# A change to a kernel

A Trainium2 kernel in Tile for eight cores. Each change is traced through the code before it is run; then its result is given, and at the end why.

## The inputs

From the reference program:

~~~python
kernel_name = 'mk_adj_resnorm_d2_adj_r2_dcb7cd'
~~~

The reference program's inputs, by name, type and shape, before any split over the cores:

~~~text
x: bfloat16 [64, 128, 256]
adj: bfloat16 [64, 128, 128]
nodemask: bfloat16 [64, 128]
L0_gnn_Wqk: bfloat16 [256, 512]
L0_gnn_Wv: bfloat16 [256, 256]
L1_gnn_W1: bfloat16 [512, 256]
L1_gnn_b1: bfloat16 [512]
L1_gnn_gamma: bfloat16 [512]
L1_gnn_beta: bfloat16 [512]
L1_gnn_W2: bfloat16 [256, 512]
L1_gnn_b2: bfloat16 [256]
~~~

## The kernel

This version passes the check below.

~~~python
from contextlib import ExitStack
import concourse.bass as bass
import concourse.tile as tile
from concourse import mybir
from concourse.libnrt import PhysicalAddress, get_dma_mask_from_physical, logical_to_physical_core_id
F32 = mybir.dt.float32
BF16 = mybir.dt.bfloat16
OP = mybir.AluOpType
AF = mybir.ActivationFunctionType
ENG = mybir.EngineType
AX = mybir.AxisListType
NB = 8
N = 128
D = 256
HD = 512
EPS = 1e-5
GROUPS = [(0, 2), (2, 2), (4, 2), (6, 2)]
PIECES = [(b, 1) for b in range(NB)]
E0 = 2 if GROUPS[0][1] == 2 else 3
E1 = E0 + 2
XT = [(0, E0), (E0, 2), (E1, NB - E1)]
XT_OF = {b + j: i for i, (b, n) in enumerate(XT) for j in range(n)}
NG = len(GROUPS)
NBANK = 7
POOL_TS, POOL_TT = 500, 650
SPLIT = [0, NG - 1]
SENDS = [tuple(range(b, b + n)) for b, n in GROUPS]
PE_COL = 0.52
COPY_COST = {("DVE", "pb"): (64, 0.52), ("DVE", "pf"): (64, 1.05), ("ACT", "pb"): (51, 0.833), ("ACT", "pf"): (51, 0.833)}
ENGINES = ("PE", "ACT", "DVE", "POOL")
ORDER = [
    0, 82, 88, 6, 97, 10, 12, 92, 148, 22, 18, 108, 157, 102, 86, 472, 153, 106, 122, 126, 160, 130, 481, 477, 166,
    411, 718, 170, 484, 406, 724, 723, 1030, 172, 494, 728, 412, 733, 416, 178, 421, 119, 490, 744, 24, 181, 426,
    115, 738, 496, 758, 430, 1036, 742, 762, 432, 200, 502, 755, 186, 446, 505, 766, 190, 768, 450, 30, 192, 34, 38,
    773, 510, 454, 1040, 67, 198, 514, 456, 1045, 218, 524, 461, 443, 206, 516, 751, 784, 222, 439, 522, 210, 44,
    1035, 793, 530, 789, 1096, 226, 214, 542, 229, 796, 534, 233, 132, 1101, 140, 238, 40, 806, 137, 247, 802, 1105,
    538, 546, 808, 75, 49, 464, 1056, 1108, 814, 53, 243, 146, 776, 817, 550, 1118, 71, 252, 553, 248, 822, 836,
    1114, 557, 261, 826, 562, 470, 257, 1120, 571, 828, 565, 1050, 1126, 264, 834, 79, 1070, 1054, 1129, 854, 572,
    576, 269, 842, 284, 1063, 581, 858, 275, 1148, 585, 846, 277, 1134, 608, 1067, 862, 297, 850, 1074, 58, 283, 865,
    588, 1078, 289, 1138, 62, 869, 1140, 613, 295, 302, 304, 874, 312, 782, 621, 1146, 879, 601, 882, 308, 1154,
    1080, 593, 888, 627, 884, 1166, 321, 316, 897, 326, 599, 1086, 893, 628, 330, 1170, 1088, 333, 920, 617, 1158,
    607, 337, 1174, 645, 900, 1162, 346, 1177, 925, 342, 632, 360, 1181, 933, 1094, 931, 348, 913, 650, 1186, 366,
    1191, 640, 905, 654, 354, 657, 1195, 636, 370, 358, 661, 938, 373, 670, 1355, 389, 1196, 1200, 377, 940, 919,
    666, 393, 684, 1205, 382, 1209, 398, 672, 386, 911, 401, 1212, 690, 957, 1359, 678, 944, 1232, 1225, 694, 682,
    962, 697, 966, 1218, 1231, 948, 969, 701, 973, 706, 1245, 952, 1223, 978, 709, 1251, 984, 982, 713, 1238, 996,
    1363, 990, 1241, 1252, 1002, 1269, 994, 1006, 1256, 1009, 1260, 1274, 1013, 1278, 1018, 1264, 1281, 1026, 1285,
    1021, 1290, 1294, 1367, 1296, 1308, 1302, 1314, 1306, 1318, 1321, 1337, 1325, 1341, 1330, 1346, 1334, 1349, 1371,
]
BANKS = [
    0, 2, 0, 6, 1, 0, 1, 5, 1, 1, 1, 6, 5, 5, 3, 3, 0, 1, 0, 1, 4, 5, 5, 3, 2, 2, 2, 1, 4, 5, 4, 3, 4, 3, 4, 3, 0, 3,
    3, 1, 4, 4, 4, 6, 4, 6, 4, 2, 2, 0, 2, 0, 4, 0, 2, 2, 2, 2, 2, 6, 6, 6, 1, 1, 3, 1, 3, 1,
]
FILL = {3: 4, 63: 1, 118: 2, 121: 4, 186: 1, 314: 4, 324: 4}
class Bank:
    def __init__(self, g):
        self.phys = None
class Op:
    def __init__(self, alts, banks):
        self.fns, self.banks = {a[0]: a[2] for a in alts}, banks
class Graph:
    def __init__(self):
        self.ops = []
    def load(self, t):
        return None
    def add(self, g, alts, deps=(), banks=()):
        self.ops.append(Op(alts, list(banks)))
        return self.ops[-1]
    def program(self):
        seen = []
        for op in self.ops:
            for b in op.banks:
                if b.phys is None:
                    b.phys = BANKS[len(seen)]
                    seen.append(b)
        return [(FILL.get(k // 4, 0), self.ops[k // 4].fns[ENGINES[k % 4]]) for k in ORDER]
def input_shard_spec():
    b = ("core_a", "core_b", "hbm")
    return {"x": (b, None, None), "adj": (b, None, None), "nodemask": (b, None)}
def kernel(tc, ins, outs):
    nc = tc.nc
    out = outs[0]
    x, adj, mask = ins["x"], ins["adj"], ins["nodemask"]
    Wqk, Wv = ins["L0_gnn_Wqk"], ins["L0_gnn_Wv"]
    W1, b1 = ins["L1_gnn_W1"], ins["L1_gnn_b1"]
    gam, bet = ins["L1_gnn_gamma"], ins["L1_gnn_beta"]
    W2, b2 = ins["L1_gnn_W2"], ins["L1_gnn_b2"]
    with (
        tc.tile_pool(name="const", bufs=1) as cp,
        tc.tile_pool(name="work", bufs=1) as wp,
        tc.tile_pool(name="ps", bufs=1, space=bass.MemoryType.PSUM) as pp,
    ):
        phys = [pp.tile([128, 512], F32, name=f"bank{i}") for i in range(NBANK)]
        def bf(bank):
            return phys[bank.phys][:].bitcast(BF16)
        def ff(bank):
            return phys[bank.phys][:]
        xs = wp.tile([128, NB, D], BF16, name="xs")
        adjs = wp.tile([128, NB, N], BF16, name="adjs")
        wv = cp.tile([128, 2, D], BF16, name="wv")
        wqkT = cp.tile([128, 4, D], BF16, name="wqkT")
        w1T = cp.tile([128, 2, HD], BF16, name="w1T")
        w2T = cp.tile([128, 4, D], BF16, name="w2T")
        xTs = [cp.tile([128, 2, n * N], BF16, name=f"xT{b}") for b, n in XT]
        rows = cp.tile([16, 128], BF16, name="rows")
        rows2 = cp.tile([12, 128], BF16, name="rows2")
        maskb = cp.tile([128, NB * N], BF16, name="maskb")
        b2r = cp.tile([128, D], BF16, name="b2r")
        nc.vector.memset(b2r[:], 0.0)
        def load_x(e, p0, p1):
            e.dma_start(out=xs[:, p0:p1, :], in_=x[p0:p1].rearrange("b n d -> n b d"))
        def load_xT(p0, p1):
            nc.sync.dma_start_transpose(out=xTs[XT_OF[p0]][:], in_=x[p0:p1].rearrange("b n d -> (b n) d"))
        def load_adj(e, p0, p1):
            e.dma_start(out=adjs[:, p0:p1, :], in_=adj[p0:p1].rearrange("b c e -> c b e"))
        nc.sync.dma_start_transpose(out=wqkT[:], in_=Wqk[:, :])
        load_xT(0, E0)
        load_xT(E0, E1)
        nc.sync.dma_start(out=rows2[8:12, :], in_=b1[:].rearrange("(k p) -> k p", p=128))
        nc.sync.dma_start(out=rows2[0:4, :], in_=gam[:].rearrange("(k p) -> k p", p=128))
        nc.sync.dma_start(out=rows2[4:8, :], in_=bet[:].rearrange("(k p) -> k p", p=128))
        nc.sync.dma_start_transpose(out=w1T[:], in_=W1[:, :])
        nc.sync.dma_start_transpose(out=w2T[:], in_=W2[:, :])
        load_xT(E1, NB)
        nc.sync.dma_start(out=b2r[0:1, :], in_=b2[:].unsqueeze(0))
        load_adj(nc.scalar, 0, E0)
        nc.scalar.dma_start(out=rows[8:16, :], in_=mask[:, :])
        nc.scalar.dma_start(out=rows[0:8, :], in_=adj[:, 0, :])
        nc.scalar.preload_act_table_set("natural_log_exp_and_others")
        def const(shape, dt, name):
            return cp.tile(shape, dt, name=name)
        identf = const([128, 128], F32, "identf")
        ident = const([128, 128], BF16, "ident")
        ident2 = const([128, 128], BF16, "ident2")
        onec = const([128, 1], BF16, "onec")
        epsc = const([128, 1], F32, "epsc")
        erow = const([128, 128], BF16, "erow")
        wz = const([128, 512], BF16, "wz")
        cols = const([128, 28], F32, "cols")
        colsb = const([128, 16], BF16, "colsb")
        gb = const([128, 4, 2], BF16, "gb")
        g1s = const([128, D], F32, "g1s")
        w2f = const([128, 4, D], F32, "w2f")
        bvecb = const([128, D], BF16, "bvecb")
        mm = const([128, 2, D], BF16, "mm")
        w2g = const([128, 4, D], BF16, "w2g")
        es = [const([128, 128], F32, f"e{i}") for i in range(NG)]
        dgs = [const([128, GROUPS[i][1]], F32, f"dg{i}") for i in range(NG)]
        gaths = [wp.tile([128, 7, pn, D], BF16, name=f"gath{i}") for i, (_, pn) in enumerate(PIECES)]
        obufs = [wp.tile([128, pn, D], BF16, name=f"obuf{i}") for i, (_, pn) in enumerate(PIECES)]
        oslot = {p0 + j: obufs[i][:, j, :] for i, (p0, pn) in enumerate(PIECES) for j in range(pn)}
        def constants():
            nc.vector.memset(wz[:], 0.0)
            nc.gpsimd.memset(identf[:], 0.0)
            nc.gpsimd.affine_select(
                out=identf[:], in_=identf[:], compare_op=OP.not_equal, fill=1.0,
                base=0, pattern=[[-1, 128]], channel_multiplier=1,
            )
            nc.vector.tensor_copy(ident[:], identf[:])
            nc.vector.tensor_scalar(ident2[:], identf[:], 2.0, None, OP.mult)
            nc.vector.memset(onec[:], 1.0)
            nc.vector.memset(erow[:], 0.0)
            nc.vector.memset(erow[0:1, :], 1.0)
            nc.vector.memset(epsc[:], EPS)
            for i in range(NG):
                nc.vector.memset(es[i][:], 0.0)
                nc.vector.memset(dgs[i][:], 0.0)
        gr = Graph()
        add = gr.add
        V, A, P, T = nc.vector, nc.scalar, nc.gpsimd, nc.tensor
        def copy_alts(dst, src, n, kind="pf", scale=None, ptr=0, engines=("DVE", "ACT")):
            alts = []
            for e in engines:
                f, c = COPY_COST[e, kind]
                cost = f + c * n + (60 if e == "DVE" else 93) * ptr
                def fn(e=e):
                    if e == "ACT":
                        A.activation(dst(), src(), AF.Copy, **({} if scale is None else {"scale": scale}))
                    elif scale is None:
                        V.tensor_copy(dst(), src())
                    else:
                        V.tensor_scalar(dst(), src(), scale, None, OP.mult)
                alts.append((e, cost, fn))
            return alts
        def pe(cols_, fn, n=1):
            return [("PE", max(cols_ * PE_COL, 25 * n), fn)]
        def dve(cost, fn):
            return [("DVE", cost, fn)]
        def act(cost, fn):
            return [("ACT", cost, fn)]
        L = {k: gr.load(t) for k, t in dict(
            ident=1000, wqkT=3140, adj0=3450 + 182 * (E0 - 2), mask=3900, wv=3850, xT0=4300 + 224 * (E0 - 2), row0=4720, x0=4700, maskb=5500, xT1=5950,
            adj1=7050, rows2=8250, x1=8250, w1T=9150, w2T=10050, xT2=10950, b2=10950, late=12000).items()}
        x_at = [L["x0"] if b + n <= E0 else L["x1"] for b, n in GROUPS]
        adj_at = [L["adj0"] if b + n <= E0 else L["adj1"] for b, n in GROUPS]
        bm = Bank(0)
        def m_fn():
            mv = ff(bm).rearrange("p (k d) -> p k d", k=2)
            for k in range(2):
                for a in range(2):
                    T.matmul(mv[:, k, :], wqkT[:, a, k * 128:(k + 1) * 128], wqkT[:, 2 + a, :], start=(a == 0), stop=(a == 1))
        o = add(0, pe(1024, m_fn), [L["wqkT"]], [bm])
        mm_r = [add(0, copy_alts(lambda k=k: mm[:, k, :], lambda k=k: ff(bm)[:, k * D:(k + 1) * D], D, "pf", scale=1.0 / 16.0), [o], [bm]) for k in range(2)]
        bc = Bank(0)
        o = add(0, pe(480, lambda: T.transpose(bf(bc)[:, 0:16], rows[:], ident[0:16, 0:16])), [L["ident"], L["mask"], L["row0"]], [bc])
        cols_r = add(0, dve(80, lambda: V.tensor_copy(cols[:, 0:16], bf(bc)[:, 0:16])), [o], [bc])
        colsb_r = add(0, dve(80, lambda: V.tensor_copy(colsb[:], bf(bc)[:, 0:16])), [o], [bc])
        maskb_r = [L["maskb"]] * NG
        b2k = Bank(0)
        o = add(0, pe(480, lambda: T.transpose(bf(b2k)[:, 0:12], rows2[:], ident[0:12, 0:12])), [L["ident"], L["rows2"]], [b2k])
        cols2_r = add(0, dve(80, lambda: V.tensor_copy(cols[:, 16:28], bf(b2k)[:, 0:12])), [o], [b2k])
        gb_r = [add(0, dve(80, lambda: V.tensor_scalar(gb[:, :, 0], bf(b2k)[:, 0:4], 1.0 / HD, None, OP.mult)), [o], [b2k]),
                add(0, dve(80, lambda: V.tensor_copy(gb[:, :, 1], bf(b2k)[:, 4:8])), [o], [b2k])]
        w1_r, w2_r = [L["w1T"]], [L["w2T"]]
        bgm = Bank(0)
        def bcast_fn(c):
            q = ff(bgm)[:, c * D:(c + 1) * D]
            for h in range(4):
                T.matmul(q, gb[:, h, c:c + 1].to_broadcast([128, 128]), w2T[:, h, :], start=(h == 0), stop=(h == 3))
        og, ob = [add(0, pe(1024, lambda c=c: bcast_fn(c)), w2_r + [gb_r[c]], [bgm]) for c in range(2)]
        bvec_r = add(0, copy_alts(lambda: bvecb[:], lambda: ff(bgm)[:, D:2 * D], D), [ob], [bgm])
        g1_r = add(0, copy_alts(lambda: g1s[:], lambda: ff(bgm)[:, 0:D], D), [og], [bgm])
        w2g_r = []
        for h in range(4):
            if h < 2:
                w2g_r.append(add(0, dve(335, lambda h=h: V.scalar_tensor_tensor(w2g[:, h, :], w2T[:, h, :], cols[:, 16 + h:17 + h], g1s[:], OP.mult, OP.subtract)), [cols2_r, w2_r[0], g1_r]))
            else:
                o = add(0, [
                    ("POOL", 450, lambda h=h: P.tensor_scalar(w2f[:, h, :], w2T[:, h, :], cols[:, 16 + h:17 + h], 0.0, OP.mult, OP.add)),
                    ("ACT", 330, lambda h=h: A.activation(w2f[:, h, :], w2T[:, h, :], AF.Copy, scale=cols[:, 16 + h:17 + h])),
                ], [cols2_r, w2_r[0]])
                w2g_r.append(add(0, [
                    ("POOL", 680, lambda h=h: P.tensor_tensor(w2g[:, h, :], w2f[:, h, :], g1s[:], OP.subtract)),
                    ("DVE", 335, lambda h=h: V.tensor_tensor(w2g[:, h, :], w2f[:, h, :], g1s[:], OP.subtract)),
                ], [o, g1_r]))
        def rstd_ops(g, var, deps, name, n=None):
            n = n or GROUPS[g][1]
            ln = wp.tile([128, n], F32, name=f"{name}_ln{g}")
            r = wp.tile([128, n], F32, name=f"{name}{g}")
            o = add(g, act(188, lambda: A.activation(ln[:], var, AF.Ln, bias=epsc[:])), deps)
            o = add(g, act(95, lambda: A.activation(r[:], ln[:], AF.Exp, scale=-0.5)), [o])
            return r, o
        def group(g):
            b0, G = GROUPS[g]
            GN = G * N
            gs = slice(b0, b0 + G)
            js = [slice(j * 128, (j + 1) * 128) for j in range(G)]
            J = range(G)
            def wt(shape, dt, name):
                return wp.tile(shape, dt, name=f"{name}_{g}")
            def flat(t):
                return t.rearrange("p a b -> p (a b)")
            H = wt([128, G, N], BF16, "H")
            adjf = adjs[:, gs, :].rearrange("p b e -> p (b e)")
            h_r = add(g, dve(64 + 0.277 * GN, lambda: V.tensor_scalar(flat(H[:]), adjf, 0.0, None, OP.not_equal)), [adj_at[g]])
            adjm = wt([128, G, N], BF16, "adjm")
            mslice = maskb[:, b0 * N:(b0 + G) * N]
            adjm_r = add(g, [("DVE", 60 + 0.55 * GN, lambda: V.tensor_tensor(flat(adjm[:]), adjf, mslice, OP.mult)),
                             ("POOL", 143 + 1.88 * GN, lambda: P.tensor_tensor(flat(adjm[:]), adjf, mslice, OP.mult))], [adj_at[g], maskb_r[g]])
            xi = XT_OF[b0]
            x0 = (b0 - XT[xi][0]) * N
            xT, xT_r = xTs[xi][:, :, x0:x0 + GN], L[f"xT{xi}"]
            bh, bcd = Bank(g), Bank(g)
            def hT_fn():
                for j in J:
                    T.transpose(bf(bh)[:, js[j]], H[:, j, :], ident[:])
            def cnt_fn():
                for j in J:
                    T.matmul(ff(bcd)[:, j:j + 1], H[:, j, :], onec[:], start=True, stop=True)
            o = add(g, pe(GN, hT_fn), [h_r, L["ident"]], [bh])
            oc = add(g, pe(2, cnt_fn, 2), [h_r], [bcd])
            HT = wt([128, G, N], BF16, "HT")
            ht_r = add(g, copy_alts(lambda: flat(HT[:]), lambda: bf(bh)[:, 0:GN], GN, "pb"), [o], [bh])
            cs, ber = wt([128, G], F32, "cs"), wt([128, G], F32, "ber")
            o = add(g, dve(67, lambda: V.tensor_scalar(cs[:], ff(bcd)[:, 0:G], 1.0, None, OP.max)), [oc], [bcd])
            ber_r = add(g, dve(81, lambda: V.reciprocal(ber[:], cs[:])), [o])
            def deg_fn():
                for j in J:
                    T.matmul(ff(bcd)[:, 8 + j:9 + j], HT[:, j, :], colsb[:, b0 + j:b0 + j + 1], start=True, stop=True)
            od = add(g, pe(2, deg_fn, 2), [ht_r, colsb_r, oc], [bcd])
            BHT = wt([128, G, N], BF16, "BHT")
            bht_r = []
            for j in J:
                bht_r.append(add(g, [
                    ("DVE", 163, lambda j=j: V.tensor_scalar(BHT[:, j, :], HT[:, j, :], ber[:, j:j + 1], None, OP.mult)),
                    ("POOL", 339, lambda j=j: P.tensor_scalar(BHT[:, j, :], HT[:, j, :], ber[:, j:j + 1], 0.0, OP.mult, OP.add)),
                    ("ACT", 293, lambda j=j: A.activation(BHT[:, j, :], HT[:, j, :], AF.Copy, scale=ber[:, j:j + 1])),
                ], [ht_r, ber_r]))
            dm, dr, dn = wt([128, G], F32, "dm"), wt([128, G], F32, "dr"), wt([128, G], BF16, "dn")
            o = add(g, dve(67, lambda: V.tensor_scalar(dm[:], ff(bcd)[:, 8:8 + G], 1e-37, None, OP.max)), [od], [bcd])
            o = add(g, dve(81, lambda: V.reciprocal(dr[:], dm[:])), [o])
            o = add(g, dve(71, lambda: V.scalar_tensor_tensor(dn[:], ff(bcd)[:, 8:8 + G], 0.0, dr[:], OP.is_gt, OP.mult)), [o], [bcd])
            bdn, bs = Bank(g), Bank(g)
            def dn_fn():
                for j in J:
                    T.transpose(bf(bdn)[:, js[j]], dn[:, j:j + 1].to_broadcast([128, 128]), ident[:])
            o = add(g, pe(GN, dn_fn), [o], [bdn])
            dnb = wt([128, GN], BF16, "dnb")
            dnb_r = add(g, copy_alts(lambda: dnb[:], lambda: bf(bdn)[:, 0:GN], GN, "pb"), [o], [bdn])
            def s_fn():
                for j in J:
                    T.matmul(ff(bs)[:, js[j]], BHT[:, j, :], HT[:, j, :], start=True, stop=True)
            o = add(g, pe(GN, s_fn), bht_r + [ht_r], [bs])
            PT = wt([128, GN], BF16, "PT")
            pt_r = add(g, dve(67 + 1.047 * GN, lambda: V.tensor_tensor(PT[:], ff(bs)[:, 0:GN], dnb[:], OP.mult)), [o, dnb_r], [bs])
            bq = Bank(g)
            def xm_fn():
                for k in range(2):
                    for kk in range(2):
                        T.matmul(ff(bq)[:, k * GN:(k + 1) * GN], mm[:, kk, k * 128:(k + 1) * 128], xT[:, kk, :], start=(kk == 0), stop=(kk == 1))
            o = add(g, pe(4 * GN, xm_fn), mm_r + [xT_r], [bq])
            xMT = wt([128, 2, GN], BF16, "xMT")
            xm_r = [add(g, copy_alts(lambda k=k: xMT[:, k, :], lambda k=k: ff(bq)[:, k * GN:(k + 1) * GN], GN), [o], [bq]) for k in range(2)]
            bt = Bank(g)
            def t_fn():
                for j in J:
                    for k in range(2):
                        T.matmul(ff(bt)[:, js[j]], xMT[:, k, js[j]], xT[:, k, js[j]], start=(k == 0), stop=(k == 1))
            o = add(g, pe(2 * GN, t_fn), xm_r + [xT_r], [bt])
            wcol = wt([128, G], F32, "wcol")
            junk = wt([128, G, N], BF16, "junk")
            w_r = []
            for j in J:
                w_r.append(add(g, dve(263, lambda j=j: V.scalar_tensor_tensor(
                    junk[:, j, :], ff(bt)[:, js[j]], cols[:, 8 + b0 + j:9 + b0 + j], adjm[:, j, :], OP.mult, OP.mult,
                    accum_out=wcol[:, j:j + 1])), [o, adjm_r, cols_r], [bt]))
            bw = Bank(g)
            o = add(g, pe(260, lambda: T.transpose(ff(bw)[0:G, 0:128], wcol[:], identf[:])), w_r + [L["ident"]], [bw])
            nmax, ssum, rs = (wt([G, 1], F32, n) for n in ("nmax", "ssum", "rs"))
            e, dg = es[g], dgs[g]
            o = add(g, dve(198, lambda: V.tensor_reduce(nmax[:], ff(bw)[0:G, 0:128], AX.X, OP.max, negate=True)), [o], [bw])
            oe = add(g, act(344, lambda: A.activation(e[0:G, :], ff(bw)[0:G, 0:128], AF.Exp, bias=nmax[:], accum_out=ssum[:])), [o], [bw])
            o = add(g, dve(75, lambda: V.reciprocal(rs[:], ssum[:])), [oe])
            o = add(g, dve(130, lambda: V.tensor_scalar(dg[0:G, :], identf[0:G, 0:G], rs[:], None, OP.mult)), [o])
            o = add(g, pe(280, lambda: T.matmul(ff(bw)[:, 256:256 + G], e[:], dg[:], start=True, stop=True)), [o, oe], [bw])
            scol = wt([128, G], F32, "scol")
            sc_r = add(g, dve(67, lambda: V.tensor_copy(scol[:], ff(bw)[:, 256:256 + G])), [o], [bw])
            bv = [Bank(g) for j in J]
            def v_fn():
                for j in J:
                    for k in range(2):
                        T.matmul(ff(bv[0])[:, j * D:(j + 1) * D], xT[:, k, js[j]], wv[:, k, :], start=(k == 0), stop=(k == 1))
            ov = add(g, pe(2 * G * D, v_fn), [xT_r, L["wv"], oe], [bv[0]])
            z = wt([128, G, D], BF16, "z")
            st, mv = wt([128, G, 6], F32, "st"), wt([128, G, 2], F32, "mv")
            x1 = wt([128, G, D], BF16, "x1")
            ag = []
            for j in J:
                o = add(g, dve(396, lambda j=j: V.scalar_tensor_tensor(z[:, j, :], ff(bv[0])[:, j * D:(j + 1) * D], scol[:, j:j + 1], xs[:, b0 + j, :], OP.mult, OP.add)), [ov, sc_r], [bv[0]])
                o = add(g, dve(335, lambda j=j: V.bn_stats(st[:, j, :], z[:, j, :])), [o])
                ag.append(add(g, dve(75, lambda j=j: V.bn_aggr(mv[:, j, :], st[:, j, :])), [o]))
            rstd, o = rstd_ops(g, mv[:, :, 1], ag, "rstdA")
            nmr1 = wt([128, G], F32, "nmr1")
            on1 = add(g, dve(71, lambda: V.scalar_tensor_tensor(nmr1[:], mv[:, :, 0], -1.0, rstd[:], OP.mult, OP.mult)), [o])
            x1_r = []
            for j in J:
                x1_r.append(add(g, [
                    ("DVE", 256, lambda j=j: V.tensor_scalar(x1[:, j, :], z[:, j, :], rstd[:, j:j + 1], nmr1[:, j:j + 1], OP.mult, OP.add)),
                    ("POOL", 527, lambda j=j: P.tensor_scalar(x1[:, j, :], z[:, j, :], rstd[:, j:j + 1], nmr1[:, j:j + 1], OP.mult, OP.add)),
                    ("ACT", 493, lambda j=j: A.activation(x1[:, j, :], z[:, j, :], AF.Identity, bias=nmr1[:, j:j + 1], scale=rstd[:, j:j + 1])),
                ], [on1]))
            bg = Bank(g)
            GT = wt([128, 2, GN], BF16, "GT")
            def gt_fn(j):
                for k in range(2):
                    T.matmul(ff(bg)[:, k * GN + j * 128:k * GN + (j + 1) * 128], x1[:, j, k * 128:(k + 1) * 128], PT[:, js[j]], start=True, stop=True)
            go = [add(g, pe(256, lambda j=j: gt_fn(j)), [x1_r[j], pt_r], [bg]) for j in J]
            gt_r = [add(g, copy_alts(lambda k=k: GT[:, k, :], lambda k=k: ff(bg)[:, k * GN:(k + 1) * GN], GN), go, [bg]) for k in range(2)]
            rT, r2 = wt([128, 4, GN], BF16, "rT"), wt([128, 4, GN], BF16, "r2")
            rt_r, r2_r = [], []
            for hh in range(2):
                bu = Bank(g)
                def u_fn(bu=bu, hh=hh):
                    for i in range(2):
                        h = hh * 2 + i
                        for k in range(2):
                            T.matmul(ff(bu)[:, i * GN:(i + 1) * GN], w1T[:, k, h * 128:(h + 1) * 128], GT[:, k, :], start=(k == 0), stop=(k == 1))
                ou = add(g, pe(4 * GN, u_fn), gt_r + w1_r, [bu])
                for i in range(2):
                    h = hh * 2 + i
                    bias = cols[:, 24 + h:25 + h]
                    o = add(g, [
                        ("ACT", 145 + 0.833 * GN, lambda h=h, i=i, bu=bu, bias=bias: A.activation(rT[:, h, :], ff(bu)[:, i * GN:(i + 1) * GN], AF.Relu, bias=bias)),
                        ("DVE", 124 + 1.047 * GN, lambda h=h, i=i, bu=bu, bias=bias: V.tensor_scalar(rT[:, h, :], ff(bu)[:, i * GN:(i + 1) * GN], bias, 0.0, OP.add, OP.max)),
                    ], [ou, cols2_r], [bu])
                    rt_r.append(o)
                    r2_r.append(add(g, [
                        ("POOL", 143 + 1.88 * GN, lambda h=h: P.tensor_tensor(r2[:, h, :], rT[:, h, :], rT[:, h, :], OP.mult)),
                        ("DVE", 60 + 0.55 * GN, lambda h=h: V.tensor_tensor(r2[:, h, :], rT[:, h, :], rT[:, h, :], OP.mult)),
                        ("ACT", 94 + 0.833 * GN, lambda h=h: A.activation(r2[:, h, :], rT[:, h, :], AF.Square)),
                    ], [o]))
            bsum, brw = Bank(g), [Bank(g) for j in J]
            tt = wt([128, G, D], BF16, "tt")
            def s1_fn():
                for j in J:
                    for h in range(4):
                        T.matmul(ff(bsum)[:, 256 + j:257 + j], rT[:, h, js[j]], onec[:], start=(h == 0), stop=(h == 3))
            def s2_fn():
                for j in J:
                    for h in range(4):
                        T.matmul(ff(bsum)[:, 258 + j:259 + j], r2[:, h, js[j]], onec[:], start=(h == 0), stop=(h == 3))
            def rw_fn(j):
                for h in range(4):
                    T.matmul(ff(brw[j])[:, 0:D], rT[:, h, js[j]], w2g[:, h, :], start=(h == 0), stop=(h == 3))
            o1 = add(g, pe(8, s1_fn, 4 * G), rt_r, [bsum])
            o2 = add(g, pe(8, s2_fn, 4 * G), r2_r, [bsum])
            orw = [add(g, pe(1024, lambda j=j: rw_fn(j)), rt_r + w2g_r, [brw[j]]) for j in J]
            msq, var = (wt([128, G], F32, n) for n in ("msq", "var"))
            om = add(g, act(190, lambda: A.activation(msq[:], ff(bsum)[:, 256:256 + G], AF.Square, scale=1.0 / HD)), [o1], [bsum])
            o = add(g, dve(71, lambda: V.scalar_tensor_tensor(var[:], ff(bsum)[:, 258:258 + G], 1.0 / HD, msq[:], OP.mult, OP.subtract)), [om, o2], [bsum])
            o = add(g, dve(70, lambda: V.tensor_scalar(var[:], var[:], 0.0, None, OP.max)), [o])
            rstd2, ors = rstd_ops(g, var[:], [o], "rstdB")
            tt_r = [add(g, dve(396, lambda j=j: V.scalar_tensor_tensor(tt[:, j, :], ff(brw[j])[:, 0:D], rstd2[:, j:j + 1], bvecb[:], OP.mult, OP.add)),
                        [ors, orw[j], bvec_r], [brw[j]]) for j in J]
            by = [Bank(g) for j in J]
            st2, mv2, nmr = wt([128, G, 6], F32, "st2"), wt([128, G, 2], F32, "mv2"), wt([128, G], F32, "nmr")
            def y_fn(j):
                yv = ff(by[j])[:, 0:D]
                T.matmul(yv, ident2[:], x1[:, j, :], start=True, stop=False)
                T.matmul(yv, erow[:], b2r[:], start=False, stop=False)
                T.matmul(yv, PT[:, js[j]], tt[:, j, :], start=False, stop=True)
            ag = []
            oy = []
            for j in J:
                o = add(g, pe(768, lambda j=j: y_fn(j)), [x1_r[j], pt_r, tt_r[j], L["b2"]], [by[j]])
                oy = [o]
                o = add(g, dve(335, lambda j=j: V.bn_stats(st2[:, j, :], ff(by[j])[:, 0:D])), [o], [by[j]])
                ag.append(add(g, dve(75, lambda j=j: V.bn_aggr(mv2[:, j, :], st2[:, j, :])), [o]))
            for part in ([[j] for j in J] if g in SPLIT else [list(J)]):
                lo, hi = part[0], part[-1] + 1
                rstd3, ors = rstd_ops(g, mv2[:, lo:hi, 1], ag[lo:hi], f"rstdC{lo}", hi - lo)
                on = add(g, dve(71, lambda lo=lo, hi=hi, rstd3=rstd3: V.scalar_tensor_tensor(nmr[:, lo:hi], mv2[:, lo:hi, 0], -1.0, rstd3[:], OP.mult, OP.mult)), [ors])
                for j in part:
                    o = add(g, [
                        ("ACT", 451, lambda j=j, r=rstd3[:, j - lo:j - lo + 1]: A.activation(oslot[b0 + j], ff(by[j])[:, 0:D], AF.Identity, bias=nmr[:, j:j + 1], scale=r)),
                        ("DVE", 450, lambda j=j, r=rstd3[:, j - lo:j - lo + 1]: V.tensor_scalar(oslot[b0 + j], ff(by[j])[:, 0:D], mv2[:, j, 0:1], r, OP.subtract, OP.mult)),
                    ], [on], [by[j]])
                    outs_of[b0 + j].append(o)
        outs_of = [[] for _ in PIECES]
        for g in range(NG):
            group(g)
        handle = []
        def open_fn():
            handle.append(stack.enter_context(tc.collective(
                replica_groups=[list(range(8))], shared_outs=[t[:] for t in gaths], sems=len(PIECES))))
        entry = add(0, [("POOL", 300, open_fn)], [L["late"]])
        for pieces in SENDS:
            o = add(0, [("POOL", 700, lambda pieces=pieces: send(handle[0], pieces))], [entry] + [o for i in pieces for o in outs_of[i]])
        program = gr.program()
        def core_of(arm, rank):
            ph = logical_to_physical_core_id(arm.logical - arm.logical % 8 + rank, arm.node_id_4, trn_type="TRN2")
            return PhysicalAddress.from_phys(ph, node_id=arm.node_id_4)
        def send(cc, pieces):
            for arm in tc.SwitchCoreId([ENG.Pool], n=256):
                r = arm.logical % 8
                root = core_of(arm, 0)
                if r == 0:
                    if 0 in pieces:
                        cc.wait_entry_barrier(synchronizes=[t[:] for t in gaths])
                else:
                    for i in pieces:
                        cc.remote_dma(
                            gaths[i][:, r - 1, :, :], obufs[i][:],
                            remote_sem=cc.sems[i], pid=root.pnc, routing_id=root.rid,
                            dma_engine_mask=get_dma_mask_from_physical(arm.pa.phys, root.phys),
                        )
        def store(cc):
            for arm in tc.SwitchCoreId([ENG.Pool, ENG.SP], n=256):
                if arm.logical % 8 == 0:
                    total = sum(bin(get_dma_mask_from_physical(core_of(arm, rr).phys, arm.pa.phys)).count("1") for rr in range(1, 8))
                    rest = out[:].rearrange("(r b) n d -> n r b d", b=NB)[:, 1:8, :, :]
                    for i, (p0, pn) in enumerate(PIECES):
                        nc.sync.dma_start(out=out[p0:p0 + pn].rearrange("b n d -> n b d"), in_=obufs[i][:])
                        cc.wait_inc(cc.sems[i], total, acquire=[gaths[i][:]])
                        for b in range(pn):
                            nc.sync.dma_start(out=rest[:, :, p0 + b, :], in_=gaths[i][:, :, b, :])
        with tc.manual_schedule(engines={ENG.PE, ENG.Activation, ENG.DVE, ENG.Pool}), ExitStack() as stack:
            constants()
            nc.gpsimd.dma_start(out=wv[:], in_=Wv[:, :].rearrange("(k p) a -> p k a", p=128))
            load_x(nc.gpsimd, 0, E0)
            nc.gpsimd.dma_start(out=maskb[:], in_=mask[:, :].flatten().unsqueeze(0).to_broadcast([128, NB * N]))
            load_adj(nc.gpsimd, E0, NB)
            load_x(nc.gpsimd, E0, NB)
            spare = pp.tile([128, 512], F32, name="spare")
            for i in range(5):
                T.matmul(spare[:], wz[:, 0:128], wz[:], start=True, stop=True)
            for fill, op in program:
                for i in range(fill):
                    T.matmul(spare[:, 0:128], wz[:, 0:128], wz[:, 0:128], start=True, stop=True)
                op()
            store(handle[0])
~~~

## The check

Each version is built for the chip and then run in the instruction-level simulator with its race detector on. The run must end, and the outputs must be finite and agree with the reference within bounds. A version can fail by a data race, a semaphore race, a deadlock, NaN or inf, wrong values, a read of memory that it has not written, or a refusal by the build. The simulator fills memory that was never written with NaN and refuses most reads of bytes that still belong to an earlier tile. Tile gives a tile its slot at its first write; tiles of one tag take their slots in the order in which the code first writes them, while other ready work may be reordered; a deadlock over slots is found when the kernel is built.

## Change 1, to the kernel above

~~~diff
--- before.py
+++ after.py
@@ -29,28 +29,28 @@
 COPY_COST = {("DVE", "pb"): (64, 0.52), ("DVE", "pf"): (64, 1.05), ("ACT", "pb"): (51, 0.833), ("ACT", "pf"): (51, 0.833)}
 ENGINES = ("PE", "ACT", "DVE", "POOL")
 ORDER = [
-    0, 82, 88, 6, 97, 10, 12, 92, 148, 22, 18, 108, 157, 102, 86, 472, 153, 106, 122, 126, 160, 130, 481, 477, 166,
-    411, 718, 170, 484, 406, 724, 723, 1030, 172, 494, 728, 412, 733, 416, 178, 421, 119, 490, 744, 24, 181, 426,
-    115, 738, 496, 758, 430, 1036, 742, 762, 432, 200, 502, 755, 186, 446, 505, 766, 190, 768, 450, 30, 192, 34, 38,
-    773, 510, 454, 1040, 67, 198, 514, 456, 1045, 218, 524, 461, 443, 206, 516, 751, 784, 222, 439, 522, 210, 44,
-    1035, 793, 530, 789, 1096, 226, 214, 542, 229, 796, 534, 233, 132, 1101, 140, 238, 40, 806, 137, 247, 802, 1105,
-    538, 546, 808, 75, 49, 464, 1056, 1108, 814, 53, 243, 146, 776, 817, 550, 1118, 71, 252, 553, 248, 822, 836,
-    1114, 557, 261, 826, 562, 470, 257, 1120, 571, 828, 565, 1050, 1126, 264, 834, 79, 1070, 1054, 1129, 854, 572,
-    576, 269, 842, 284, 1063, 581, 858, 275, 1148, 585, 846, 277, 1134, 608, 1067, 862, 297, 850, 1074, 58, 283, 865,
-    588, 1078, 289, 1138, 62, 869, 1140, 613, 295, 302, 304, 874, 312, 782, 621, 1146, 879, 601, 882, 308, 1154,
-    1080, 593, 888, 627, 884, 1166, 321, 316, 897, 326, 599, 1086, 893, 628, 330, 1170, 1088, 333, 920, 617, 1158,
-    607, 337, 1174, 645, 900, 1162, 346, 1177, 925, 342, 632, 360, 1181, 933, 1094, 931, 348, 913, 650, 1186, 366,
-    1191, 640, 905, 654, 354, 657, 1195, 636, 370, 358, 661, 938, 373, 670, 1355, 389, 1196, 1200, 377, 940, 919,
-    666, 393, 684, 1205, 382, 1209, 398, 672, 386, 911, 401, 1212, 690, 957, 1359, 678, 944, 1232, 1225, 694, 682,
-    962, 697, 966, 1218, 1231, 948, 969, 701, 973, 706, 1245, 952, 1223, 978, 709, 1251, 984, 982, 713, 1238, 996,
-    1363, 990, 1241, 1252, 1002, 1269, 994, 1006, 1256, 1009, 1260, 1274, 1013, 1278, 1018, 1264, 1281, 1026, 1285,
-    1021, 1290, 1294, 1367, 1296, 1308, 1302, 1314, 1306, 1318, 1321, 1337, 1325, 1341, 1330, 1346, 1334, 1349, 1371,
+    0, 82, 88, 92, 10, 5, 12, 97, 148, 22, 87, 108, 153, 122, 472, 126, 157, 102, 106, 18, 130, 160, 481, 477, 166,
+    411, 406, 170, 484, 718, 412, 115, 172, 494, 416, 421, 119, 178, 490, 723, 432, 181, 728, 724, 1030, 496, 426,
+    446, 24, 738, 186, 502, 200, 450, 30, 505, 190, 430, 454, 192, 34, 733, 38, 1036, 510, 742, 456, 198, 514, 75,
+    132, 753, 218, 524, 461, 443, 206, 137, 516, 67, 1045, 222, 784, 210, 1035, 744, 1096, 226, 789, 522, 214, 758,
+    542, 439, 229, 1040, 140, 793, 40, 530, 233, 1105, 238, 1101, 146, 796, 247, 241, 464, 534, 1108, 1355, 546,
+    1056, 53, 252, 248, 751, 802, 44, 261, 806, 71, 257, 550, 538, 1118, 808, 553, 264, 762, 79, 49, 814, 62, 557,
+    817, 284, 562, 766, 269, 1114, 571, 822, 768, 277, 470, 836, 567, 826, 289, 1050, 58, 828, 297, 576, 275, 1054,
+    572, 834, 776, 294, 773, 1120, 854, 304, 581, 1067, 316, 585, 842, 283, 301, 1126, 588, 321, 846, 1063, 1129,
+    858, 308, 601, 608, 850, 862, 326, 1134, 865, 330, 607, 312, 1138, 782, 869, 333, 874, 593, 1140, 1070, 878, 883,
+    1148, 337, 1074, 621, 1146, 342, 599, 884, 613, 888, 1088, 1078, 1154, 348, 897, 627, 893, 346, 628, 617, 1080,
+    900, 1166, 645, 1085, 1158, 920, 913, 1170, 632, 354, 905, 360, 1162, 933, 650, 1174, 911, 1094, 636, 1177, 358,
+    925, 366, 640, 939, 1181, 654, 918, 373, 657, 1186, 370, 940, 930, 377, 1191, 389, 948, 1194, 661, 957, 382, 666,
+    385, 1200, 1196, 944, 670, 393, 672, 1205, 1359, 962, 398, 1209, 966, 684, 969, 678, 401, 952, 690, 973, 1212,
+    682, 694, 978, 697, 1232, 982, 701, 1217, 706, 996, 1225, 710, 1245, 984, 1222, 1363, 1237, 1002, 1250, 1229,
+    1252, 1242, 713, 990, 1256, 1264, 1006, 994, 1269, 1009, 1260, 1274, 1278, 1013, 1281, 1018, 1022, 1285, 1025,
+    1290, 1367, 1294, 1296, 1308, 1302, 1306, 1314, 1321, 1318, 1325, 1337, 1330, 1334, 1341, 1346, 1371, 1350,
 ]
 BANKS = [
-    0, 2, 0, 6, 1, 0, 1, 5, 1, 1, 1, 6, 5, 5, 3, 3, 0, 1, 0, 1, 4, 5, 5, 3, 2, 2, 2, 1, 4, 5, 4, 3, 4, 3, 4, 3, 0, 3,
-    3, 1, 4, 4, 4, 6, 4, 6, 4, 2, 2, 0, 2, 0, 4, 0, 2, 2, 2, 2, 2, 6, 6, 6, 1, 1, 3, 1, 3, 1,
+    0, 3, 5, 4, 1, 2, 4, 3, 0, 0, 0, 6, 3, 3, 4, 4, 4, 2, 4, 1, 2, 3, 5, 0, 1, 1, 1, 0, 3, 3, 6, 6, 5, 3, 5, 0, 4, 2,
+    2, 0, 5, 5, 5, 6, 5, 5, 0, 0, 6, 2, 6, 2, 3, 1, 1, 3, 6, 6, 5, 0, 2, 3, 1, 1, 0, 5, 0, 5,
 ]
-FILL = {3: 4, 63: 1, 118: 2, 121: 4, 186: 1, 314: 4, 324: 4}
+FILL = {3: 4, 108: 2, 118: 1, 121: 4, 313: 2, 324: 9}
 class Bank:
     def __init__(self, g):
         self.phys = None
@@ -331,7 +331,7 @@
             oe = add(g, act(344, lambda: A.activation(e[0:G, :], ff(bw)[0:G, 0:128], AF.Exp, bias=nmax[:], accum_out=ssum[:])), [o], [bw])
             o = add(g, dve(75, lambda: V.reciprocal(rs[:], ssum[:])), [oe])
             o = add(g, dve(130, lambda: V.tensor_scalar(dg[0:G, :], identf[0:G, 0:G], rs[:], None, OP.mult)), [o])
-            o = add(g, pe(280, lambda: T.matmul(ff(bw)[:, 256:256 + G], e[:], dg[:], start=True, stop=True)), [o, oe], [bw])
+            o = add(g, pe(300, lambda: T.matmul(ff(bw)[:, 256:256 + G], e[:], dg[:], start=True, stop=True)), [o, oe], [bw])
             scol = wt([128, G], F32, "scol")
             sc_r = add(g, dve(67, lambda: V.tensor_copy(scol[:], ff(bw)[:, 256:256 + G])), [o], [bw])
             bv = [Bank(g) for j in J]
@@ -444,7 +444,7 @@
                 replica_groups=[list(range(8))], shared_outs=[t[:] for t in gaths], sems=len(PIECES))))
         entry = add(0, [("POOL", 300, open_fn)], [L["late"]])
         for pieces in SENDS:
-            o = add(0, [("POOL", 700, lambda pieces=pieces: send(handle[0], pieces))], [entry] + [o for i in pieces for o in outs_of[i]])
+            o = add(0, [("POOL", 500, lambda pieces=pieces: send(handle[0], pieces))], [entry] + [o for i in pieces for o in outs_of[i]])
         program = gr.program()
         def core_of(arm, rank):
             ph = logical_to_physical_core_id(arm.logical - arm.logical % 8 + rank, arm.node_id_4, trn_type="TRN2")
~~~

### Trace

1. The diff, hunk by hunk.
   - `ORDER`: new emission order, and new engines for some ops (5, 87, 241, 385, 1350 and others). It touches every buffer that the ops read or write.
   - `BANKS`: new physical bank for each of the 68 `Bank` objects.
   - `FILL`: different filler matmuls into `spare` only.
   - `pe(280...)` to `pe(300...)`: a cost.
   - `("POOL", 700` to `("POOL", 500`: a cost.

2. The two costs. `Op.__init__` keeps `{a[0]: a[2]}` and the banks; the cost is dropped. `add` ignores `deps` too, and `program()` returns ops exactly as `ORDER` lists them. Nothing at build time sorts or checks dependencies, so `ORDER` must itself be a legal order.

3. Decoding. Code k means op `k // 4` on `ENGINES[k % 4]`.
   - Ops 0-19 are global and group 0 is 20-100: 73 ops through `bn_aggr` of batch 1 at op 92, then 4 for each of two split parts.
   - Group 1 is 101-178, since `SPLIT` is [0, 3] and the unsplit tail has 5 ops. Group 2 is 179-256 and group 3 is 257-337.
   - The entry is op 338, and 338*4+3 = 1355. The sends are ops 339-342: codes 1359, 1363, 1367, 1371. All five are present, which confirms the numbering.

4. `BANKS` length: 4 global banks plus 16 per group over 4 groups is 68; the new list has 38 + 30 = 68. The group 0 list is bh 1, bcd 2, bdn 4, bs 3, bq/bt/bw 0, bv 6, bg 3, bu 3 and 4, bsum 4, brw 4 and 2, by 4 and 1.

5. Is a bank overwritten while still live? First trips:
   - `148` writes bank 0 after `10` and `5` have read bm.
   - `472` (group 1 xm) writes bank 1 after `97` read bh.
   - `412` writes bank 2 after the bcd readers `122`, `102`, `130`.
   - `416` writes bank 3 after `22` and `18` read bc.

   Middle trips:
   - `132` takes bank 4 after `733` read group 2's bh.
   - `524` takes bank 0 after `198`.
   - `1096` takes bank 6 after `218` and `206`.
   - `40` takes bank 4 after `137`, and `284` takes it after `53` and `49`.
   - `836` takes bank 6 after `1118` and `1114`.

   Later trips:
   - `312` takes bank 4 after `321` and `326`.
   - `1148` takes bank 0 after `782`.
   - `360` takes bank 1 after `1085`.
   - `948` takes bank 6 after `645` and `650`.

   Each reuse follows the last read in emission order, and these are accesses to the same `phys` tile. Tile serializes same-bank pairs of two engines, so the checked places hold.

6. Does the early transpose of constants or weights matter? `12` needs `ident` and `rows`, both emitted before the program. `316` needs all of `w2g`: `71`, `79`, `62`, `58` come earlier. `49` follows `44`. These data dependencies hold.

7. Engine changes. `87` is `adjm` on Pool with SBUF operands only; `5` is an ACT copy from PSUM; `241` is ACT Identity from SBUF; `385` is ACT from PSUM. The Trainium skill's PSUM page bars GpSimd from PSUM, and none of these Pool alternatives names a PSUM operand. All four exist in `alts`.

8. The entry, `1355`, is now emitted just after `1108`, much earlier. It only runs `open_fn`, filling `handle`, and every send comes later. Pool compute after the entry is ordinary work. No fault is drawn from the collective's inner wait lines.

9. Send 0, code 1359. `SENDS[0]` is (0, 1), so on ranks other than 0 it runs `cc.remote_dma(gaths[i][:, r - 1, :, :], obufs[i][:], ...)` for i = 0 and 1. Who writes those two buffers first?
   - `oslot[0]` is written by op 96. Code `385` opens its row, ahead of `1359`.
   - `oslot[1]` is written by op 100, `A.activation(oslot[b0 + j], ...)` with j = 1, code `401`.

   The new row reads `385, 1200, 1196, 944, 670, 393, 672, 1205, 1359, 962, 398, 1209, 966, 684, 969, 678, 401`. The send is emitted eight entries before the only write of `obufs[1]`; even `398`, the `nmr` that the write needs, comes later. The previous order had `401, 1212, 690, 957, 1359`.

10. Could something else order it? The dependency `[o for i in pieces for o in outs_of[i]]` is passed to `add`, which discards it. Tile tracks hazards in emission order inside `manual_schedule`, so a read emitted before the write becomes a write-after-read: `401` waits for the send, not the reverse. No `memset` of `obufs` exists: only `b2r`, `wz`, `identf`, `onec`, `erow`, `epsc`, `es`, `dgs` are set. So `obufs[1]` is read with no earlier writer, and it has not even been given a slot by a first write.

11. The other sends.
    - 1363 carries pieces 2 and 3. Piece 2 is `710`, earlier; piece 3 is op 178, code `713`, found a row later (`1252, 1242, 713`). Same fault.
    - 1367 carries 4 and 5, written by `1022` and `1025`, both earlier; that one is sound.
    - 1371 carries 6 and 7. Piece 7 is op 337, now code `1350`, the very last entry, after `1371`. Same fault again.

12. `FILL` keys are op positions by `k // 4`; they only add matmuls into `spare`, whose contents nobody reads.

13. Weighing. Banks and compute order hold where traced. Three of four sends read an output tile before its only writer in program order. This is certain on every schedule, since the tracked order runs from the early read to the later write. The first met is piece 1 in `1359`: a read of memory never written. NaN in the output or a refusal at build are only other names for the same event. The forecast is a failure on the unwritten read.

Verdict before the run: it reads memory that it has not written, or goes out of bounds (chance of passing: 3 in 100).

### Result

The version read memory that it had not written, or went out of bounds.

~~~text
concourse.bass_interp.WorkerFailure: Worker process crashed during simulation: 4 (exit code 1)
Worker 4 raised RuntimeError: Attempt to read data for sbuf tensor obuf1_170 (id: 51) accessed memory that's uninitialized
~~~

## Trying a fix

Steps 9 and 11 found this: worker 4 refuses `obuf1_170`, the piece-1 source of send 1359, whose writer is 401. A repair must put each send behind both its writers, so 1363 goes behind 713 and 1371 behind 1350 too.

~~~diff
--- before.py
+++ after.py
@@ -42,8 +42,8 @@
     900, 1166, 645, 1085, 1158, 920, 913, 1170, 632, 354, 905, 360, 1162, 933, 650, 1174, 911, 1094, 636, 1177, 358,
     925, 366, 640, 939, 1181, 654, 918, 373, 657, 1186, 370, 940, 930, 377, 1191, 389, 948, 1194, 661, 957, 382, 666,
-    385, 1200, 1196, 944, 670, 393, 672, 1205, 1359, 962, 398, 1209, 966, 684, 969, 678, 401, 952, 690, 973, 1212,
-    682, 694, 978, 697, 1232, 982, 701, 1217, 706, 996, 1225, 710, 1245, 984, 1222, 1363, 1237, 1002, 1250, 1229,
-    1252, 1242, 713, 990, 1256, 1264, 1006, 994, 1269, 1009, 1260, 1274, 1278, 1013, 1281, 1018, 1022, 1285, 1025,
-    1290, 1367, 1294, 1296, 1308, 1302, 1306, 1314, 1321, 1318, 1325, 1337, 1330, 1334, 1341, 1346, 1371, 1350,
+    385, 1200, 1196, 944, 670, 393, 672, 1205, 962, 398, 1209, 966, 684, 969, 678, 401, 1359, 952, 690, 973, 1212,
+    682, 694, 978, 697, 1232, 982, 701, 1217, 706, 996, 1225, 710, 1245, 984, 1222, 1237, 1002, 1250, 1229,
+    1252, 1242, 713, 1363, 990, 1256, 1264, 1006, 994, 1269, 1009, 1260, 1274, 1278, 1013, 1281, 1018, 1022, 1285, 1025,
+    1290, 1367, 1294, 1296, 1308, 1302, 1306, 1314, 1321, 1318, 1325, 1337, 1330, 1334, 1341, 1346, 1350, 1371,
 ]
 BANKS = [
~~~

Every `obufs` tile now has its write emitted before the send that reads it, so the tracked hazard is write then read. No code is added or lost, and the compute order and `BANKS` stay as they are. Following each bank and each operand through `ORDER` shows no other early use. What remains is a fault hidden behind the first, for instance from the entry 1355 standing earlier among Pool work; that risk looks small. Chance of passing: 91 in 100.

The patched version passed the check.

The run confirms that the order of sends and writers was the fault; the patched version was not run on a chip. The patch cures it: only `1359`, `1363` and `1371` move, and banks, costs, fillers and compute order stay as changed. It gives up the earlier places of three sends in `ORDER`. Moving `398` and `401`, `713`, and `1350` ahead of their sends should mend it too, but that was not run. No run tested the three moves of the patch singly.

## Why change 1 failed

The rule comes from the code: `add` drops `deps`, and `program()` emits exactly what `ORDER` lists, so no edge from `outs_of` holds a send back. Tile tracks accesses as they are traced. The original `ORDER` protected the same send lines, with `401`, `713` and `1349` ahead of their sends. A chip would give wrong output (not run): the send would push whatever bytes the source held to rank 0, which stores them in `out`.

The trace in hindsight. Step 9 decided it; op 100, code `401` and the eight entries recount correctly. Step 11 is right as well: three of four sends lead a writer, and the patched version has none of these faults.

The group numbering in step 3, the bank list in step 4 and the reuses listed in step 5 recount correctly. The patch moves only sends, which name no bank, so the patched version runs the changed `BANKS` and the changed compute order, and its pass bears those steps out.

Step 10's "it has not even been given a slot by a first write" applies the slot rule given under the check and decided nothing: the build went through, and the message names a tensor with an id, read during simulation. Step 13's "a refusal at build are only other names" is false: the build succeeded and the simulator stopped at the read. Step 8 left the collective's inner lines open. Step 1's "68 `Bank` objects" is loose: `bv` makes a second bank per group that no op names, so 72 are made and 68 are given a physical bank, as step 4 counts. Nor is the bank new for each of them: `bm`, the first, stays on bank 0.

To carry over. Where a fixed order table replaces a dependency graph whose `deps` are discarded, decode the code of every op, sends included, and check that each buffer it reads has been written by an op earlier in the table or by code before it; for a send, do so piece by piece.
